# A change to a kernel

A Trainium2 kernel in raw Bass. Each change is traced through the code before it is run; then its result is given, and at the end why.

## The inputs

From the reference program:

~~~python
kernel_name = 'mk_rec_standalone_d1_rec_r8_1f0f46'
_drawn_inputs = setup_inputs
def setup_inputs(seed: int=0):
    np.random.seed(seed)
    _w = jnp.asarray
    def _rec_inputs():
        import jax
        import jax.numpy as jnp
        _rk = jax.random.key(seed)
        r_hist_items = -0.000161372 + 0.999968 * jax.random.normal(jax.random.fold_in(_rk, 1), (512, 200, 128), jnp.float32)
        r_hist_mask = jax.random.bernoulli(jax.random.fold_in(_rk, 2), 0.5013, (512, 200))
        r_hist_age_hours = jax.random.uniform(jax.random.fold_in(_rk, 3), (512, 200), jnp.float32, 0.0, 168)
        r_hist_popularity = jax.random.uniform(jax.random.fold_in(_rk, 4), (512, 200), jnp.float32, 0.0, 0.999999)
        return (r_hist_items, r_hist_mask, r_hist_age_hours, r_hist_popularity)
    r_hist_items, r_hist_mask, r_hist_age_hours, r_hist_popularity = _rec_inputs()
    def _L0_rec_setup():
        import jax, jax.numpy as jnp
        import numpy as np
        B, T, D = (512, 200, 128)
        K_SHORT = 5
        key = jax.random.key(seed)
        ks = jax.random.split(key, 8)
        hist_items = jax.random.normal(ks[0], (B, T, D), dtype=jnp.float32)
        hist_mask = jax.random.randint(ks[1], (B, T), 0, 2).astype(bool)
        hist_mask = hist_mask.at[:, 0].set(True)
        hist_age_hours = jax.random.uniform(ks[2], (B, T), dtype=jnp.float32) * 168.0
        hist_popularity = jax.random.uniform(ks[3], (B, T), dtype=jnp.float32)
        s = 1.0 / float(np.sqrt(D))
        Wq = jax.random.normal(ks[4], (D, D), dtype=jnp.float32) * s
        Wk = jax.random.normal(ks[5], (D, D), dtype=jnp.float32) * s
        Wv = jax.random.normal(ks[6], (D, D), dtype=jnp.float32) * s
        gate_w = jax.random.normal(ks[7], (1, 2), dtype=jnp.float32) * 0.5
        gate_b = jnp.zeros((1,), dtype=jnp.float32)
        ln_gamma = jnp.ones((D,), dtype=jnp.float32)
        ln_beta = jnp.zeros((D,), dtype=jnp.float32)
        decay_alpha = jnp.asarray(0.05, dtype=jnp.float32)
        return {'hist_items': hist_items, 'hist_mask': hist_mask, 'hist_age_hours': hist_age_hours, 'hist_popularity': hist_popularity, 'Wq': Wq, 'Wk': Wk, 'Wv': Wv, 'gate_w': gate_w, 'gate_b': gate_b, 'ln_gamma': ln_gamma, 'ln_beta': ln_beta, 'decay_alpha': decay_alpha}
    _L0_rec_all = _L0_rec_setup()
    _L0_rec_in = {k: v for k, v in _L0_rec_all.items() if k in ('Wq', 'Wk', 'Wv', 'gate_w', 'gate_b', 'ln_gamma', 'ln_beta', 'decay_alpha')}
    del _L0_rec_all
    return {'r_hist_items': r_hist_items, 'r_hist_mask': r_hist_mask, 'r_hist_age_hours': r_hist_age_hours, 'r_hist_popularity': r_hist_popularity, 'L0_rec_Wq': _L0_rec_in['Wq'], 'L0_rec_Wk': _L0_rec_in['Wk'], 'L0_rec_Wv': _L0_rec_in['Wv'], 'L0_rec_gate_w': _L0_rec_in['gate_w'], 'L0_rec_gate_b': _L0_rec_in['gate_b'], 'L0_rec_ln_gamma': _L0_rec_in['ln_gamma'], 'L0_rec_ln_beta': _L0_rec_in['ln_beta'], 'L0_rec_decay_alpha': _L0_rec_in['decay_alpha']}
def setup_inputs(seed=0):
    import zlib
    import numpy as np
    out = dict(_drawn_inputs(seed))
    spreads = {'L0_rec_ln_gamma': (1.0, 0.2), 'L0_rec_ln_beta': (0.0, 0.1)}
    factors = {'r_hist_popularity': 64.0, 'L0_rec_gate_w': 8.0}
    for name, (base, spread) in spreads.items():
        noise = np.random.default_rng([zlib.crc32(name.encode()), seed]).standard_normal(out[name].shape)
        drawn = base * np.exp(spread * noise) if base else spread * noise
        out[name] = jnp.asarray(drawn.astype(out[name].dtype))
    for name, factor in factors.items():
        out[name] = (out[name] * factor).astype(out[name].dtype)
    return out
~~~

## The kernel

This version passes the check below. Parts that the changes do not touch are left out, as marked.

~~~python
import concourse.bass as bass
from concourse import mybir
from concourse.alu_op_type import AluOpType as ALU
from contextlib import ExitStack
F32 = mybir.dt.float32
U8 = mybir.dt.uint8
I32 = mybir.dt.int32
U32 = mybir.dt.uint32
ACT = mybir.ActivationFunctionType
AX = mybir.AxisListType
NUSER, NITEM, D = 512, 200, 128
P = 128
LAST = 5
PU = 8
ROWS = NITEM // PU
TU = P // PU
NTILE = NUSER // TU
PAIR = 2
NPAIR = NTILE // PAIR
GP = 4
NGROUP = NPAIR // GP
SLOTS = 10
PROWS = PAIR * ROWS
CG = 4
LONE_ROW_AFTER = ROWS // 2 - CG
PUSERS = PAIR * TU
SLOTS_OF_GROUP = GP * PAIR
MEAN_AT = 2 * D
WX_BEHIND = 6
LEAD = 7
LAST_TILE = NTILE - 1
ROWS_AHEAD = 4
LAST_PAIR = NPAIR - 1
FIRST_LONE = NTILE - 2 * PAIR
FOLD_AFTER = {NTILE + 3: LAST_PAIR - 2, NTILE + 5: LAST_PAIR - 1, NTILE + 6: LAST_PAIR}
KEPT_AT, FIRST_KEPT = 8, 4
HALF = 12
LATE_PAIRS = 2
BIG, FLOOR, TINY = 3.0e38, -1.0e38, 1e-12
Q32 = 32
SCALE = float(D) ** -0.5
DOTS, DOTS_LAST = 17, 21
GPROD = ROWS - DOTS
POOL_IOTA = 6
POOL_CONSTANTS = 20
BLOCKS = P // Q32
GATE_STEP = 4
ST_AT = 2 * Q32
DVE_BANKS = 3
TAKEN_PARTS = {3: (0, 2), 4: (2, 4), 5: (4, LAST)}
GROUP_ROWS = GP * PROWS
POOL_OWN = 3
BUSY_SLOTS = 3
BUSY_FIRST, BUSY_LEAD, BUSY_LAST = 13, 4, {NTILE - 4: 2}
def build(nc, items, mask, age, pop, Wq, Wk, Wv, gate_w, gate_b, gamma, beta, decay_alpha, out):
    items_t = items.rearrange("u t d -> (u t d)").rearrange("(g p n) -> g p n", p=P, n=ROWS * D)
    items_rows = items.rearrange("u t d -> (u t) d")
    mask_t, age_t = (a.rearrange("u t -> (u t)").rearrange("(g j n) -> j g n", j=BLOCKS, n=Q32 * ROWS) for a in (mask, age))
    mask_n = mask.rearrange("(q u) t -> u q t", u=P)
    age_rows, pop_rows = (a.rearrange("u (t o) -> (u t) o", o=1) for a in (age, pop))
    ctx = ExitStack()
    with ctx:
        def sb(name, shape, dt=F32):
            return ctx.enter_context(nc.sbuf_tensor(name, shape, dt))
        def bank(name):
            return ctx.enter_context(nc.psum_tensor(name, [P, 512], F32))
        def sem(name):
            return ctx.enter_context(nc.semaphore(name))
        x = sb("x", [P, SLOTS, ROWS * D])
        wq, wk, wv = sb("wq", [P, D]), sb("wk", [P, D]), sb("wv", [P, D])
        wqk, wv_t = sb("wqk", [P, D]), sb("wv_t", [P, D])
        ident = sb("ident", [P, P])
        ones = sb("ones", [P, 1])
        own = sb("own", [P, TU])
        fold, fold_odd = sb("fold", [P, TU]), sb("fold_odd", [P, TU])
        own_rows = sb("own_rows", [P, CG * 2, TU])
        gam, bet = sb("gam", [P, D]), sb("bet", [P, D])
        gw, gb, da = sb("gw", [P, 2]), sb("gb", [P, 1]), sb("da", [P, 1])
        mask_s = sb("mask_s", [P, Q32 * ROWS], U8)
        hide_s = sb("hide_s", [P, Q32 * ROWS])
        mask_f = sb("mask_f", [P, NTILE, ROWS])
        mask_u = sb("mask_u", [P, NGROUP, NITEM], U8)
        decay_s = sb("decay_s", [P, Q32 * ROWS])
        hide = sb("hide", [P, NTILE * ROWS])
# ... lines 85 to 99 left out
        sums = sb("sums", [P, PAIR, D])
# ... lines 101 to 113 left out
        wx = sb("wx", [P, 2, PAIR, 2 * D])
# ... lines 115 to 118 left out
        vare, half, rstd = sb("vare", [P, 1]), sb("half", [P, 1]), sb("rstd", [P, 1])
# ... lines 120 to 123 left out
        ps_group = bank("ps_group")
# ... lines 125 to 137 left out
        pool_setup, dve_setup, act_setup = sem("pool_setup"), sem("dve_setup"), sem("act_setup")
        wqk_done, wqk_ready = sem("wqk_done"), sem("wqk_ready")
        wv_turned, wv_ready = sem("wv_turned"), sem("wv_ready")
        sp_exp_in, sp_exp, sp_ln_in, sp_ln, alpha_ready, decay_exp = (
            sem("sp_exp_in"), sem("sp_exp"), sem("sp_ln_in"), sem("sp_ln"), sem("alpha_ready"), sem("decay_exp"))
# ... lines 143 to 150 left out
        cnt_ready, cnt_spread, rcnt_rows_ready = sem("cnt_ready"), sem("cnt_spread"), sem("rcnt_rows_ready")
        mean_done, mean_copied = sem("mean_done"), sem("mean_copied")
        query_done, query_ready = sem("query_done"), sem("query_ready")
        gprod_ready = sem("gprod_ready")
        dots_done, gsums_done = sem("dots_done"), sem("gsums_done")
        kept_ready, pmax_ready, pmax_turned = sem("kept_ready"), sem("pmax_ready"), sem("pmax_turned")
        numax_ready, nmax_ready = sem("numax_ready"), sem("nmax_ready")
        exp_done, pblk_ready, last_block_ready = sem("exp_done"), sem("pblk_ready"), sem("last_block_ready")
        wx_done, wx_copied, wx_folded = sem("wx_done"), sem("wx_copied"), sem("wx_folded")
        wsum_ready, den_done, rden_ready, scale_ready = (
            sem("wsum_ready"), sem("den_done"), sem("rden_ready"), sem("scale_ready"))
        att_t_ready, long_done = sem("att_t_ready"), sem("long_done")
        user_ready, bn_ready, mv_ready, var_ready = sem("user_ready"), sem("bn_ready"), sem("mv_ready"), sem("var_ready")
        rstd_ready, centred_ready, y_ready = sem("rstd_ready"), sem("centred_ready"), sem("y_ready")
        dve_passed = sem("dve_passed")
        y_stored = sem("y_stored")
        block = ctx.enter_context(nc.Block())
        def steps(step, last_step, first=0):
            for s in range(first, last_step + 1):
                step(s // GP, s % GP)
        def slots(slot, first=0):
            for n in range(first, NTILE + WX_BEHIND + 3):
                slot(n)
        def tile(n):
            return 0 <= n < NTILE
        def query_slot(n):
            return n if n < LEAD else n + 1
        def dots_of(n):
            return DOTS_LAST if n == LAST_TILE else DOTS
        def masked_blocks(n):
            return n + 1 if n < PAIR else n // PAIR + PAIR
        def weighted_blocks(n):
            return n // PAIR + 1 if n < FIRST_LONE else FIRST_LONE // PAIR + 1 + n - FIRST_LONE
        def at(s, t):
            return (s * PAIR + t) % SLOTS
        def x_parts(n):
            return ((0, HALF), (HALF, ROWS)) if n == 0 else ((0, ROWS),)
        def x_wait(n, part):
            tiles = [m for m in range(n % SLOTS, n + 1, SLOTS) if len(x_parts(m)) > part]
            return (x_loaded if part == 0 else x_rest)[n % SLOTS], 16 * len(tiles)
        def has(s, back, n=NPAIR):
            return 0 <= s - back < n
        def sum_bank(s, t):
            return ps_acc[2 * (s * PAIR + t) % 3]
        def wx_bank(s, t):
            return ps_acc[(2 * (s * PAIR + t + WX_BEHIND) + 1) % 3]
        def mean_cols(s, t):
            return sum_bank(s, t)[:, MEAN_AT:MEAN_AT + TU]
        def rows(i, a, b):
            return x[:, i, a * D:b * D].rearrange("p (r d) -> p r d", d=D)
        @block.sync
        def _(sp):
            def store(q):
                sp.wait_ge(y_ready, q + 1)
                sp.dma_start(out[bass.ds(q * P, P), :], y[:, bass.ds(q, 1), :].rearrange("p q d -> p (q d)")
                             ).then_inc(y_stored, 16)
            def load(n):
                i = n % SLOTS
                if n >= SLOTS:
                    sp.wait_ge(wx_done, n - SLOTS + 1)
                for (a, b), loaded in zip(x_parts(n), (x_loaded, x_rest)):
                    sp.dma_start(x[:, i, a * D:b * D], items_t[n, :, a * D:b * D]).then_inc(loaded[i], 16)
            for j in range(BLOCKS // 2):
                sp.dma_start(mask_s[j * Q32:(j + 1) * Q32, :], mask_t[j, :, :]).then_inc(ld_mask_s, 16)
            load(0)
            for dst, src in ((wq, Wq), (wk, Wk)):
                sp.dma_start(dst[:, :], src).then_inc(ld_weights, 16)
            sp.dma_start(mask_u[:, :, :], mask_n).then_inc(ld_mask_u, 16)
            load(1)
            load(2)
            for j in range(BLOCKS):
                sp.dma_start(decay_s[j * Q32:(j + 1) * Q32, :], age_t[j, :, :]).then_inc(ld_age_s, 16)
            load(3)
            load(4)
            sp.dma_start(wv[:, :], Wv).then_inc(ld_wv, 16)
            load(5)
            sp.dma_start(gw[:, :], gate_w.broadcast_to([P, 2])).then_inc(ld_small, 16)
            sp.dma_start(gb[:, :], gate_b.unsqueeze(0).broadcast_to([P, 1])).then_inc(ld_small, 16)
            load(6)
            for dst, src in ((gam, gamma), (bet, beta)):
                sp.dma_start(dst[:, :], src.unsqueeze(0).broadcast_to([P, D])).then_inc(ld_norm, 16)
            for n in range(7, NTILE):
                load(n)
            for q in range(NGROUP):
                store(q)
            sp.wait_ge(y_stored, 16 * NGROUP)
        @block.gpsimd
        def _(pool):
            made = [0]
            def link(ins):
                made[0] += 1
                ins.then_inc(pool_setup, 1)
                pool.wait_ge(pool_setup, made[0])
            def select(ap, op, pattern, base, mult, fill):
                link(nc.gpsimd.affine_select(out=ap, in_=ap, compare_op=op, fill=fill, base=base,
                                             pattern=pattern, channel_multiplier=mult))
            def build_mblk(n, tiles=PAIR):
                s, t = divmod(n, PAIR)
                if n >= 2 * PAIR:
                    pool.wait_ge(sum_done, n - 2 * PAIR + tiles)
                nc.gpsimd.tensor_tensor(mblk[:, s % 2, t:t + tiles, :, :].rearrange("p t r u -> p (t r) u"),
                                        own[:, :].unsqueeze(1).broadcast_to([P, tiles * ROWS, TU]),
                                        mask_f[:, n:n + tiles, :].rearrange("p t r -> p (t r)").unsqueeze(2).broadcast_to(
                                            [P, tiles * ROWS, TU]), ALU.mult).then_inc(mblk_ready, 1)
            def build_pblk(n, tiles=PAIR):
                s, t = divmod(n, PAIR)
# ... lines 257 to 259 left out
                nc.gpsimd.tensor_tensor(pblk[:, s % 2, t:t + tiles, :, :].rearrange("p t r u -> p (t r) u"),
                                        own[:, :].unsqueeze(1).broadcast_to([P, tiles * ROWS, TU]),
                                        ex[:, t:t + tiles, :].rearrange("p t r -> p (t r)").unsqueeze(2).broadcast_to(
                                            [P, tiles * ROWS, TU]), ALU.mult).then_inc(pblk_ready, 1)
            def products(n):
                s, t = divmod(n, PAIR)
                pool.wait_ge(query_ready, s * PAIR + t + 1)
                if has(s, 1):
                    pool.wait_ge(gsums_done, (s - 1) * PAIR + t + 1)
                k = ROWS - dots_of(n)
                nc.gpsimd.tensor_tensor(gprod[:, t, 0:k * D].rearrange("p (r d) -> p r d", d=D), rows(at(s, t), ROWS - k, ROWS),
                                        query[:, s % 2, t, :].unsqueeze(1).broadcast_to([P, k, D]),
                                        ALU.mult).then_inc(gprod_ready, 1)
            def inverse_deviation(q):
                pool.wait_ge(var_ready, q + 1)
                nc.gpsimd.tensor_tensor(rstd[:, :], vare[:, :], half[:, :], ALU.pow).then_inc(rstd_ready, 1)
            link(nc.gpsimd.memset(own[:, :], 1.0))
            select(own[:, :], ALU.is_ge, [[-PU, TU]], 0, 1, 0.0)
            select(own[:, :], ALU.is_ge, [[PU, TU]], PU - 1, -1, 0.0)
            link(nc.gpsimd.tensor_copy(own_rows[:, :, :], own[:, :].unsqueeze(1).broadcast_to([P, CG * 2, TU])))
            link(nc.gpsimd.iota(user0[:, :], [[NITEM * P, NGROUP]], base=0, channel_multiplier=NITEM,
                                allow_small_or_imprecise_dtypes=True))
            link(nc.gpsimd.iota(pos[:, :, :], [[0, NGROUP], [1, LAST]], base=0, channel_multiplier=0,
                                allow_small_or_imprecise_dtypes=True))
            assert made[0] == POOL_IOTA
            link(nc.gpsimd.memset(fold[:, :], 0.0))
            for c in range(CG):
                select(fold[:, :], ALU.not_equal, [[-1, TU]], -32 * c, 1, 1.0)
            link(nc.gpsimd.memset(fold_odd[:, :], 0.0))
            for c in range(CG):
                select(fold_odd[:, :], ALU.not_equal, [[-1, TU]], -32 * c - TU, 1, 1.0)
            link(nc.gpsimd.memset(ident[:, :], 0.0))
            select(ident[:, :], ALU.not_equal, [[-1, P]], 0, 1, 1.0)
            link(nc.gpsimd.memset(ones[:, :], 1.0))
            link(nc.gpsimd.memset(half[:, :], -0.5))
            pool.wait_ge(mask_ready, 1)
            build_mblk(0, 1)
            build_mblk(1, 1)
            def add_decay():
                pool.wait_ge(hidden_ready, 1)
                pool.wait_ge(decay_ln, 1)
                nc.gpsimd.tensor_tensor(hide_s[:, :], hide_s[:, :], decay_s[:, :], ALU.add).then_inc(hide_added, 1)
            def gather(g):
                if has(g, 2):
                    pool.wait_ge(short_done, g - 1)
                nc.gpsimd.indirect_dma_start(
                    out=taken[:, g % 2, :, :].rearrange("p i d -> p (i d)"), out_offset=None, in_=items_rows,
                    in_offset=bass.IndirectOffsetOnAxis(ap=first_row[:, g:g + 1], axis=0)).then_inc(gathered, 16)
            def slot(n):
                g, i = divmod(n, SLOTS_OF_GROUP)
                w = n - WX_BEHIND + 1
                if w == LAST_TILE - 1:
                    build_pblk(w, 1)
                elif tile(w) and w % PAIR == 0 and w < FIRST_LONE:
                    build_pblk(w)
                if i == 0 and has(g, 2, NGROUP):
                    inverse_deviation(g - 2)
                if tile(n + 2) and n % PAIR == 0:
                    build_mblk(n + 2)
                if n == 2:
                    add_decay()
                if tile(n) and query_slot(n) == n:
                    products(n)
                if tile(n - 1) and query_slot(n - 1) == n:
                    products(n - 1)
                if n == NTILE:
# ... lines 326 to 333 left out
                    gather(0)
                if i == 6 and 0 < g < NGROUP:
                    gather(g)
            def gather_context(j):
                q, (dst, src) = j // 2, ((pop_taken, pop_rows), (age_taken, age_rows))[j % 2]
                nc.gpsimd.indirect_dma_start(
                    out=dst[:, q, :], out_offset=None, in_=src,
                    in_offset=bass.IndirectOffsetOnAxis(ap=first_row[:, q:q + 1], axis=0)).then_inc(last_gathered, 16)
            slots(slot)
            assert made[0] == POOL_CONSTANTS
        @block.tensor
        def _(pe):
            def sum_rows(dst, blk, s, t, col, loaded=()):
                for m in range(ROWS):
                    for a, part_loaded, count in loaded:
                        if a == m:
                            pe.wait_ge(part_loaded, count)
                    c = 32 * ((m + col) % CG)
                    ins = nc.tensor.matmul(dst[c:c + TU, 0:D], blk[:, s % 2, t, m, :], x[:, at(s, t), m * D:(m + 1) * D],
                                           start=(m < CG), stop=(m >= ROWS - CG))
                return ins
            def sum_row_pairs(dst, blk, s, t, col):
                for j in range(ROWS // 2):
                    c, m = 32 * ((j + col) % CG), 2 * j
                    nc.tensor.matmul(dst[c:c + 2 * TU, 0:2 * D], blk[:, s % 2, t, m:m + 2, :].rearrange("p r u -> p (r u)"),
                                     x[:, at(s, t), m * D:(m + 2) * D],
                                     start=(j < CG), stop=(j >= ROWS // 2 - CG and j != LONE_ROW_AFTER))
                c, m = 32 * ((LONE_ROW_AFTER + col) % CG), ROWS - 1
                return nc.tensor.matmul(dst[c:c + TU, 0:D], blk[:, s % 2, t, m, :], x[:, at(s, t), m * D:(m + 1) * D],
                                        start=False, stop=True)
            def keep_busy(dst, count):
                turned = own_rows[:, :, :].rearrange("p c u -> p (c u)")
                for _ in range(count):
                    nc.tensor.matmul(dst, turned, turned, start=True, stop=True)
            def make_mean(s, t):
                pe.wait_ge(sum_copied, s * PAIR + t + 1)
                nc.tensor.matmul(mean_cols(s, t), sums[:, t, :], fold[:, :], start=True, stop=True).then_inc(mean_done, 1)
            def make_query(s, t):
                pe.wait_ge(mean_copied, s * PAIR + t + 1)
                if not has(s, 1):
                    pe.wait_ge(wqk_ready, 1)
                if has(s, 1):
                    pe.wait_ge(dots_done, (s - 1) * PAIR + t + 1)
                nc.tensor.matmul(c_query[t], mean_p[:, t, :, :].rearrange("p u c -> p (u c)"), wqk[:, :],
                                 start=True, stop=True).then_inc(query_done, 1)
            def fold_pair(s):
                g, c = s // GP, PUSERS * (s % GP)
                if s % GP == 0:
                    if has(g, 1):
                        pe.wait_ge(att_t_ready, g)
                    else:
                        pe.wait_ge(wv_ready, 1)
                for t in range(PAIR):
                    pe.wait_ge(wx_copied, s * PAIR + t + 1)
                    users = ps_group[:, c + t * TU:c + (t + 1) * TU]
                    nc.tensor.matmul(users, wx[:, s % 2, t, 0:D], fold[:, :], start=True, stop=False)
                    ins = nc.tensor.matmul(users, wx[:, s % 2, t, D:2 * D], fold_odd[:, :], start=False, stop=True)
                ins.then_inc(wx_folded, 1)
            def masked_sums(n):
                s, t = divmod(n, PAIR)
                loaded = [(a, *x_wait(n, j)) for j, (a, b) in enumerate(x_parts(n))]
                pe.wait_ge(mblk_ready, masked_blocks(n))
                if n > WX_BEHIND + 1:
                    pe.wait_ge(wx_copied, n - WX_BEHIND - 1)
                sum_rows(sum_bank(s, t), mblk, s, t, 0, loaded).then_inc(sum_done, 1)
            def weighted_sums(n):
                s, t = divmod(n, PAIR)
                if n > 2:
                    pe.wait_ge(wx_copied, n - 2)
                if tile(n + WX_BEHIND - 1):
                    pe.wait_ge(mean_copied, n + WX_BEHIND)
                keep_busy(wx_bank(s, t)[:, 3 * D:4 * D], BUSY_LAST.get(n, 0))
                if n == LAST_TILE:
                    pe.wait_ge(last_block_ready, 1)
                else:
                    pe.wait_ge(pblk_ready, weighted_blocks(n))
                sum_row_pairs(wx_bank(s, t), pblk, s, t, 1).then_inc(wx_done, 1)
            def sum_weights(g):
                pe.wait_ge(wsum_ready, g)
                if g == NGROUP:
                    pe.wait_ge(short_copied, g)
                if g == 1:
                    pe.wait_ge(gate_ready, 1)
                nc.tensor.matmul(ps_fin[:, 0:1], wsum_blk[:, :, :].rearrange("p t u -> p (t u)"), ones[:, :],
                                 start=True, stop=True).then_inc(den_done, 1)
            def make_short(q):
                pe.wait_ge(taken_scaled, (q + 1) * LAST)
                if has(q, 1):
                    pe.wait_ge(user_ready, q)
                for i in range(LAST):
                    ins = nc.tensor.matmul(short_v, ident[:, :], taken[:, q % 2, i, :], start=(i == 0), stop=(i == LAST - 1))
                ins.then_inc(short_done, 1)
            def make_long(g):
                pe.wait_ge(short_copied, g)
                pe.wait_ge(rden_ready, g)
                pe.wait_ge(att_t_ready, g)
                nc.tensor.matmul(ps_fin[:, 256:384], att_t[:, :], wv_t[:, :], start=True, stop=True).then_inc(long_done, 1)
            def slot(n):
                g, i = divmod(n, SLOTS_OF_GROUP)
                w = n - WX_BEHIND
                if tile(n):
                    masked_sums(n)
                if n == 0:
                    pe.wait_ge(ld_weights, 32)
                    nc.tensor.matmul(ps_group[:, 0:D], wq[:, :], wk[:, :], start=True, stop=True).then_inc(wqk_done, 1)
                early = n < 2 * WX_BEHIND
                if early and tile(n - 1) and query_slot(n - 1) == n:
                    make_query(*divmod(n - 1, PAIR))
                if tile(w):
                    weighted_sums(w)
                if n == NTILE + 1:
                    make_short(NGROUP - 1)
                if w == LAST_TILE:
                    sum_weights(g)
                if not early and tile(n - 1) and query_slot(n - 1) == n:
                    make_query(*divmod(n - 1, PAIR))
                if tile(n):
                    make_mean(*divmod(n, PAIR))
                if tile(n) and query_slot(n) == n:
                    make_query(*divmod(n, PAIR))
                if n <= NTILE and tile(w - 1) and w % PAIR == 0:
                    fold_pair(w // PAIR - 1)
                if n in FOLD_AFTER:
                    fold_pair(FOLD_AFTER[n])
                if i == 4 and 0 < g < NGROUP:
                    sum_weights(g)
                if i == 6 and 0 < g < NGROUP:
                    pe.wait_ge(rden_ready, g)
                    make_short(g - 1)
                if i == 7 and 0 < g:
                    make_long(g)
                if n <= BUSY_SLOTS:
                    keep_busy(ps_group[:, D:2 * D], BUSY_LEAD)
                if n == 5:
                    pe.wait_ge(ld_wv, 16)
                    nc.tensor.transpose(ps_group[:, 0:D], wv[:, :], ident[:, :]).then_inc(wv_turned, 1)
            pe.wait_ge(pool_setup, POOL_OWN + 1)
            keep_busy(ps_group[:, D:2 * D], BUSY_FIRST)
            pe.wait_ge(pool_setup, POOL_CONSTANTS)
            pe.wait_ge(cnt_ready, 1)
            nc.tensor.matmul(ps_fin[:, 0:NTILE], own_rows[:, :, :].rearrange("p c u -> p (c u)"), cnt_p[:, :],
                             start=True, stop=True).then_inc(cnt_spread, 1)
            pe.wait_ge(dve_setup, DVE_BANKS)
            slots(slot)
        @block.scalar
        def _(act):
            def sum_products(n, a, b):
                s, t = divmod(n, PAIR)
                if a == 0:
                    if has(s, 2):
                        act.wait_ge(kept_ready, s - 1)
                    act.wait_ge(gprod_ready, s * PAIR + t + 1)
                for r in range(a, b):
                    src = gprod[:, t, r * D:(r + 1) * D]
                    at_row = dots_of(n) + r
                    ins = nc.scalar.activation(src, src, ACT.Copy, accum_out=score[:, s % 2, t, at_row:at_row + 1])
                if b == ROWS - dots_of(n):
                    ins.then_inc(gsums_done, 1)
            def copy_sums(n):
                s, t = divmod(n, PAIR)
                act.wait_ge(sum_done, s * PAIR + t + 1)
                if has(s, 1):
                    act.wait_ge(mean_done, (s - 1) * PAIR + t + 1)
                nc.scalar.activation(sums[:, t, :], sum_bank(s, t)[:, 0:D], ACT.Copy,
                                     scale=rcnt_rows[:, bass.ds(s * PAIR + t, 1)]).then_inc(sum_copied, 1)
            def copy_weighted(n):
                s, t = divmod(n, PAIR)
                if has(s, 2):
                    act.wait_ge(wx_folded, s - 1)
                act.wait_ge(wx_done, s * PAIR + t + 1)
                nc.scalar.activation(wx[:, s % 2, t, :], wx_bank(s, t)[:, 0:2 * D], ACT.Copy).then_inc(wx_copied, 1)
            def copy_mean(n):
                s, t = divmod(n, PAIR)
                act.wait_ge(mean_done, s * PAIR + t + 1)
                nc.scalar.activation(mean_p[:, t, :, :], mean_cols(s, t).unsqueeze(2).broadcast_to([P, TU, PU]), ACT.Copy
                                     ).then_inc(mean_copied, 1)
            def copy_query(n):
                s, t = divmod(n, PAIR)
                act.wait_ge(query_done, s * PAIR + t + 1)
                if has(s, 2):
                    act.wait_ge(gprod_ready, (s - 2) * PAIR + t + 1)
                nc.scalar.activation(query[:, s % 2, t, :], c_query[t], ACT.Copy).then_inc(query_ready, 1)
            def exponential(n):
                s, t = divmod(n, PAIR)
                act.wait_ge(nmax_ready, s + 1 + (t if s == LAST_PAIR else 0))
                if has(s, 1):
                    act.wait_ge(pblk_ready, weighted_blocks((s - 1) * PAIR + t))
                if s % GP == 0 and has(s, 1) and t == 0:
                    act.wait_ge(wsum_ready, s // GP)
                i = (s % GP) * PAIR + t
                nc.scalar.activation(ex[:, t, :], kept[:, s % 2, t, 0:ROWS], ACT.Exp, bias=nmax_p[:, s % 2, t:t + 1],
                                     accum_out=wsum[:, i:i + 1]).then_inc(exp_done, 1)
            def log_decay():
                act.wait_ge(alpha_ready, 1)
                act.wait_ge(ld_age_s, 16 * BLOCKS)
                nc.scalar.activation(decay_s[:, :], decay_s[:, :], ACT.Exp, scale=soft[:, 5:6]).then_inc(decay_exp, 1)
                act.wait_ge(decay_exp, 1)
                act.wait_ge(tiny_ready, 1)
                nc.scalar.activation(decay_s[:, :], decay_s[:, :], ACT.Ln, bias=tiny[:, :]).then_inc(decay_ln, 1)
            def scale_taken(q, a, b):
                if a == 0:
                    act.wait_ge(gathered, q * 16 + 16)
                    act.wait_ge(gate_ready, 1)
                for i in range(a, b):
                    row = taken[:, q % 2, i, :]
                    nc.scalar.activation(row, row, ACT.Copy, scale=lw[:, bass.ds(q, 1), i]).then_inc(taken_scaled, 1)
            def copy_short(q):
                act.wait_ge(short_done, q + 1)
                if has(q, 1):
                    act.wait_ge(user_ready, q)
                nc.scalar.activation(short[:, :], short_v, ACT.Copy).then_inc(short_copied, 1)
            def exp_gate():
                act.wait_ge(gate_in, 1)
                nc.scalar.activation(st_v[:, 10:12, :], st_v[:, 8:10, :], ACT.Exp).then_inc(gate_exp, 1)
            def copy_att(g):
                act.wait_ge(wx_folded, g * GP)
                nc.scalar.activation(att_t[:, :], ps_group[:, 0:P], ACT.Copy).then_inc(att_t_ready, 1)
            def lead_slot(n):
                copy_sums(n)
                copy_mean(n)
                copy_query(n)
                if n == 2:
                    log_decay()
                if n == 2 * PAIR:
                    exponential(0)
                    exponential(1)
                if tile(n - 1):
                    sum_products(n - 1, 0, GPROD)
            def slot(n):
                w = n - WX_BEHIND - 1
                if n < LEAD:
                    lead_slot(n)
                    return
                if n == NTILE + 1:
                    sum_products(n - 3, ROWS_AHEAD, GPROD)
                    exponential(n - 5)
                    exponential(n - 4)
                if n == NTILE + 2:
                    copy_short(NGROUP - 1)
                    sum_products(LAST_TILE, 0, ROWS - DOTS_LAST)
                if n == NTILE + 3:
                    exponential(LAST_TILE - 1)
                if n == NTILE + 5:
                    exponential(LAST_TILE)
                if tile(w) and n != NTILE + 2:
                    copy_weighted(w)
                if n >= SLOTS_OF_GROUP and n % SLOTS_OF_GROUP == SLOTS_OF_GROUP - 1:
                    copy_att(n // SLOTS_OF_GROUP)
                if tile(n - 1) and query_slot(n - 1) == n:
                    copy_mean(n - 1)
                if n > LEAD + 1 and n <= NTILE and tile(n - 3):
                    sum_products(n - 3, ROWS_AHEAD, GPROD)
                if n > SLOTS_OF_GROUP and n % SLOTS_OF_GROUP == SLOTS_OF_GROUP - 1 and n < NTILE:
                    copy_short(n // SLOTS_OF_GROUP - 1)
                if n % PAIR == 1 and n <= NTILE:
                    exponential(n - 5)
                    exponential(n - 4)
                if tile(n):
                    copy_sums(n)
                g, i = divmod(n, SLOTS_OF_GROUP)
                if 0 < g < NGROUP and i in TAKEN_PARTS:
                    scale_taken(g - 1, *TAKEN_PARTS[i])
                if n == NTILE:
                    scale_taken(NGROUP - 1, 0, LAST)
                if n == NTILE + 1:
                    copy_weighted(w + 1)
                elif n > LEAD and tile(n - 2):
                    sum_products(n - 2, 0, ROWS_AHEAD)
                if tile(n - 1) and query_slot(n - 1) == n:
                    copy_query(n - 1)
                if n == PAIR * GATE_STEP + 2:
                    exp_gate()
            for j in range(BLOCKS // 2, BLOCKS):
                act.dma_start(mask_s[j * Q32:(j + 1) * Q32, :], mask_t[j, :, :]).then_inc(ld_mask_s, 16)
            act.dma_start(da[:, :], decay_alpha.unsqueeze(0).broadcast_to([P, 1])).then_inc(ld_alpha, 16)
            nc.scalar.preload_act_table_set("natural_log_exp_and_others")
            act.wait_ge(sp_exp_in, 1)
            nc.scalar.activation(soft[:, 1:2], soft[:, 0:1], ACT.Exp).then_inc(sp_exp, 1)
            act.wait_ge(sp_ln_in, 1)
            nc.scalar.activation(soft[:, 3:4], soft[:, 2:3], ACT.Ln).then_inc(sp_ln, 1)
            act.wait_ge(rcnt_rows_ready, 1)
            slots(slot)
        @block.vector
        def _(dve):
            made = [0]
            def link(ins):
                made[0] += 1
                ins.then_inc(dve_setup, 1)
                dve.wait_ge(dve_setup, made[0])
            V = nc.vector
            CNT, LOW, FIRST, DEN, RDEN, SPOP, T0, Z, ZNEG, ZABS, EZNEG, EZABS, GATE = (st_v[:, n, :] for n in range(13))
            RDEN_S, SAGE, T1, Z_S, GDIV = (st[:, n, :] for n in range(5))
            def setup_mask():
                dve.wait_ge(ld_mask_s, 16 * BLOCKS)
                link(V.tensor_copy(hide_s[:, :], mask_s[:, :]))
                V.transpose(mask_f[:, :, :].rearrange("p g r -> p r g"),
                            hide_s[:, :].rearrange("p (q r) -> p r q", r=ROWS)).then_inc(mask_ready, 1)
            def setup_counts():
                dve.wait_ge(mask_ready, 1)
                V.tensor_reduce(cnt_p[:, :], mask_f[:, :, :], AX.X, ALU.add).then_inc(cnt_ready, 1)
            def setup_hidden():
                V.tensor_scalar(hide_s[:, :], hide_s[:, :], -1.0, BIG, ALU.add, ALU.mult).then_inc(hidden_ready, 1)
            def setup_inverse_counts():
                dve.wait_ge(cnt_spread, 1)
                link(V.tensor_scalar(cnt_rows[:, :], ps_fin[:, 0:NTILE], 1e-6, None, ALU.add))
                V.reciprocal(rcnt_rows[:, :], cnt_rows[:, :]).then_inc(rcnt_rows_ready, 1)
            def setup_first_rows():
# ... lines 641 to 644 left out
                link(V.tensor_scalar(FIRST, LOW, 0.0, None, ALU.max))
                dve.wait_ge(pool_setup, POOL_IOTA)
                V.tensor_tensor(first_row[:, :], FIRST, user0[:, :], ALU.add).then_inc(rows_ready, 1)
            def setup_wqk():
                dve.wait_ge(wqk_done, 1)
                V.tensor_scalar(wqk[:, :], ps_group[:, 0:D], SCALE, None, ALU.mult).then_inc(wqk_ready, 1)
            def setup_wv():
                dve.wait_ge(wv_turned, 1)
                V.tensor_copy(wv_t[:, :], ps_group[:, 0:D]).then_inc(wv_ready, 1)
            def setup_alpha():
                dve.wait_ge(ld_alpha, 16)
# ... lines 656 to 663 left out
            def setup_hide():
                dve.wait_ge(hide_added, 1)
                link(V.transpose(hide[:, :].rearrange("p (g r) -> p r g", r=ROWS),
                                 hide_s[:, :].rearrange("p (q r) -> p r q", r=ROWS)))
            def setup_valid():
                link(V.tensor_scalar(DEN, CNT, float(LAST), None, ALU.min))
                link(V.reciprocal(RDEN, DEN))
                link(V.reciprocal(RDEN_S, DEN))
                link(V.tensor_tensor(pos[:, :, :], pos[:, :, :], FIRST.unsqueeze(2).broadcast_to([P, NGROUP, LAST]), ALU.add))
                link(V.tensor_tensor(valid_v, pos[:, :, :], CNT.unsqueeze(2).broadcast_to([P, NGROUP, LAST]), ALU.is_lt))
# ... lines 674 to 698 left out
            def group_hide(g):
                link(V.tensor_copy(hide_v, hide[:, g * GROUP_ROWS:(g + 1) * GROUP_ROWS]))
            def part(s, t):
                return (slice(0, PAIR), s + 1) if t is None else (slice(t, t + 1), s + 1 + t)
# ... lines 703 to 711 left out
            def partition_max(s, t=None):
                tiles, n = part(s, t)
                dve.wait_ge(kept_ready, n)
                V.tensor_reduce(pmax[:, tiles], kept[:, s % 2, tiles, :], AX.X, ALU.max
                                ).then_inc(pmax_ready, 1)
            def turn_max(s, t=None):
                tiles, n = part(s, t)
                dve.wait_ge(pmax_ready, n)
                V.transpose(pmax_t[:, :], pmax[:, :]).then_inc(pmax_turned, 1)
            def user_max(s, t=None):
                tiles, n = part(s, t)
                dve.wait_ge(pmax_turned, n)
                V.tensor_reduce(numax[:, :], pmax_t[:, :].rearrange("p (u c) -> p u c", c=PU), AX.X, ALU.max, negate=True
                                ).then_inc(numax_ready, 1)
            def turn_user_max(s, t=None):
                tiles, n = part(s, t)
                dve.wait_ge(numax_ready, n)
                if t == 1:
                    dve.wait_ge(exp_done, s * PAIR + 1)
                V.transpose(nmax_p[:, s % 2, :].rearrange("p (u c) -> p u c", c=PU),
                            numax[:, :].unsqueeze(2).broadcast_to([P, Q32 // PU, PU])).then_inc(nmax_ready, 1)
# ... lines 733 to 743 left out
            def last_block():
                dve.wait_ge(exp_done, NTILE)
                dve.wait_ge(wx_done, NTILE - 2 * PAIR)
                V.tensor_tensor(pblk[:, LAST_PAIR % 2, PAIR - 1, :, :], own_v.unsqueeze(1).broadcast_to([P, ROWS, TU]),
                                ex[:, PAIR - 1, :].unsqueeze(2).broadcast_to([P, ROWS, TU]), ALU.mult
                                ).then_inc(last_block_ready, 1)
            def lay_out_sums(s):
                dve.wait_ge(exp_done, (s - 1) * PAIR)
                V.tensor_tensor(wsum_blk[:, :, :], own_v.unsqueeze(1).broadcast_to([P, GP * PAIR, TU]),
                                wsum[:, :].unsqueeze(2).broadcast_to([P, GP * PAIR, TU]), ALU.mult
                                ).then_inc(wsum_ready, 1)
            def dots(s, k, t, a, b):
# ... lines 756 to 761 left out
                if a < b == dots_of(s * PAIR + t):
                    ins.then_inc(dots_done, 1)
            def finish_scales(g):
                dve.wait_ge(den_done, g)
                V.reciprocal(rden_v, ps_fin[:, 0:1]).then_inc(rden_ready, 1)
                dve.wait_ge(rden_ready, g)
                V.tensor_tensor(long_scale[:, :], rden_v, stay_[:, bass.ds(g - 1, 1)], ALU.mult
                                ).then_inc(scale_ready, 1)
            def finish_user(g):
                dve.wait_ge(long_done, g)
                dve.wait_ge(scale_ready, g)
                V.scalar_tensor_tensor(out=user_v, in0=ps_fin[:, 256:384], scalar=long_scale[:, :],
                                       in1=short[:, :], op0=ALU.mult, op1=ALU.add).then_inc(user_ready, 1)
            def finish_stats(g):
                dve.wait_ge(user_ready, g)
                V.bn_stats(bn[:, :], user_v).then_inc(bn_ready, 1)
            def finish_moments(g):
                dve.wait_ge(bn_ready, g)
                dve.sem_inc(dve_passed, 1)
                V.bn_aggr(mv[:, :], bn[:, :]).then_inc(mv_ready, 1)
            def finish_variance(g):
                dve.wait_ge(mv_ready, g)
                V.tensor_scalar(vare[:, :], mv[:, 1:2], 1e-5, None, ALU.add).then_inc(var_ready, 1)
            def finish_centre(g):
                dve.wait_ge(mv_ready, g)
                V.scalar_tensor_tensor(out=user_v, in0=user_v, scalar=mv[:, 0:1], in1=gam[:, :],
                                       op0=ALU.subtract, op1=ALU.mult).then_inc(centred_ready, 1)
            def finish_scale(g):
                dve.wait_ge(rstd_ready, g)
                dve.wait_ge(centred_ready, g)
                V.scalar_tensor_tensor(out=y[:, bass.ds(g - 1, 1), :].rearrange("p q d -> p (q d)"), in0=user_v,
                                       scalar=rstd[:, :], in1=bet[:, :], op0=ALU.mult, op1=ALU.add
                                       ).then_inc(y_ready, 1)
# ... lines 795 to 839 left out
            assert made[0] == DVE_BANKS
            dve.wait_ge(pool_setup, POOL_OWN)
            link(V.tensor_copy(own_v, own[:, :]))
            link(V.memset(pmax[:, :], 0.0))
# ... lines 844 to 856 left out
def kernel(**inputs):
# ... lines 858 to 864 left out
    for name in names:
        a = _np.ascontiguousarray(inputs[name])
        arrays[f"in_{name}_dram"] = a
        args.append(nc.dram_tensor(f"in_{name}_dram", a.shape, mybir.dt.from_np(a.dtype), kind="ExternalInput").ap())
    out = nc.dram_tensor("out_dram", (NUSER, D), F32, kind="ExternalOutput").ap()
# ... lines 870 to 873 left out
~~~

## The check

Each version is built for the chip and then run in the instruction-level simulator with its race detector on. The run must end, and the outputs must be finite and agree with the reference within bounds. A version can fail by a data race, a semaphore race, a deadlock, NaN or inf, wrong values, a read of memory that it has not written, or a refusal by the build. The simulator fills memory that was never written with NaN and refuses most reads of bytes that still belong to an earlier tile.

## Change 1, to the kernel above

~~~diff
--- before.py
+++ after.py
@@ -43,6 +43,8 @@
 GPROD = ROWS - DOTS
 POOL_IOTA = 6
 POOL_CONSTANTS = 20
+POOL_SPREAD = 23
+HALVES = GP // PAIR
 BLOCKS = P // Q32
 GATE_STEP = 4
 ST_AT = 2 * Q32
@@ -50,7 +52,6 @@
 TAKEN_PARTS = {3: (0, 2), 4: (2, 4), 5: (4, LAST)}
 GROUP_ROWS = GP * PROWS
 POOL_OWN = 3
-BUSY_SLOTS = 3
 BUSY_FIRST, BUSY_LEAD, BUSY_LAST = 13, 4, {NTILE - 4: 2}
 def build(nc, items, mask, age, pop, Wq, Wk, Wv, gate_w, gate_b, gamma, beta, decay_alpha, out):
     items_t = items.rearrange("u t d -> (u t d)").rearrange("(g p n) -> g p n", p=P, n=ROWS * D)
@@ -72,7 +73,10 @@
         ident = sb("ident", [P, P])
         ones = sb("ones", [P, 1])
         own = sb("own", [P, TU])
-        fold, fold_odd = sb("fold", [P, TU]), sb("fold_odd", [P, TU])
+        fold_z, fold_odd_z = sb("fold_z", [P, 3 * TU]), sb("fold_odd_z", [P, 3 * TU])
+        fold, fold_odd = fold_z[:, TU:2 * TU], fold_odd_z[:, TU:2 * TU]
+        gather_users = sb("gather_users", [P, HALVES, PAIR, TU])
+        att_half = sb("att_half", [P, HALVES, D])
         own_rows = sb("own_rows", [P, CG * 2, TU])
         gam, bet = sb("gam", [P, D]), sb("bet", [P, D])
         gw, gb, da = sb("gw", [P, 2]), sb("gb", [P, 1]), sb("da", [P, 1])
@@ -157,6 +161,7 @@
         numax_ready, nmax_ready = sem("numax_ready"), sem("nmax_ready")
         exp_done, pblk_ready, last_block_ready = sem("exp_done"), sem("pblk_ready"), sem("last_block_ready")
         wx_done, wx_copied, wx_folded = sem("wx_done"), sem("wx_copied"), sem("wx_folded")
+        half_copied, att_turned = sem("half_copied"), sem("att_turned")
         wsum_ready, den_done, rden_ready, scale_ready = (
             sem("wsum_ready"), sem("den_done"), sem("rden_ready"), sem("scale_ready"))
         att_t_ready, long_done = sem("att_t_ready"), sem("long_done")
@@ -282,12 +287,12 @@
             link(nc.gpsimd.iota(pos[:, :, :], [[0, NGROUP], [1, LAST]], base=0, channel_multiplier=0,
                                 allow_small_or_imprecise_dtypes=True))
             assert made[0] == POOL_IOTA
-            link(nc.gpsimd.memset(fold[:, :], 0.0))
+            link(nc.gpsimd.memset(fold_z[:, :], 0.0))
+            link(nc.gpsimd.memset(fold_odd_z[:, :], 0.0))
             for c in range(CG):
-                select(fold[:, :], ALU.not_equal, [[-1, TU]], -32 * c, 1, 1.0)
-            link(nc.gpsimd.memset(fold_odd[:, :], 0.0))
+                select(fold, ALU.not_equal, [[-1, TU]], -32 * c, 1, 1.0)
             for c in range(CG):
-                select(fold_odd[:, :], ALU.not_equal, [[-1, TU]], -32 * c - TU, 1, 1.0)
+                select(fold_odd, ALU.not_equal, [[-1, TU]], -32 * c - TU, 1, 1.0)
             link(nc.gpsimd.memset(ident[:, :], 0.0))
             select(ident[:, :], ALU.not_equal, [[-1, P]], 0, 1, 1.0)
             link(nc.gpsimd.memset(ones[:, :], 1.0))
@@ -295,6 +300,9 @@
             pool.wait_ge(mask_ready, 1)
             build_mblk(0, 1)
             build_mblk(1, 1)
+            link(nc.gpsimd.memset(gather_users[:, :, :, :], 0.0))
+            for h in range(PAIR):
+                select(gather_users[:, :, :, :], ALU.not_equal, [[-TU, HALVES], [-2 * 2 * TU, PAIR], [-1, TU]], -2 * TU * h, 1, 1.0)
             def add_decay():
                 pool.wait_ge(hidden_ready, 1)
                 pool.wait_ge(decay_ln, 1)
@@ -340,7 +348,7 @@
                     out=dst[:, q, :], out_offset=None, in_=src,
                     in_offset=bass.IndirectOffsetOnAxis(ap=first_row[:, q:q + 1], axis=0)).then_inc(last_gathered, 16)
             slots(slot)
-            assert made[0] == POOL_CONSTANTS
+            assert made[0] == POOL_SPREAD
         @block.tensor
         def _(pe):
             def sum_rows(dst, blk, s, t, col, loaded=()):
@@ -367,7 +375,7 @@
                     nc.tensor.matmul(dst, turned, turned, start=True, stop=True)
             def make_mean(s, t):
                 pe.wait_ge(sum_copied, s * PAIR + t + 1)
-                nc.tensor.matmul(mean_cols(s, t), sums[:, t, :], fold[:, :], start=True, stop=True).then_inc(mean_done, 1)
+                nc.tensor.matmul(mean_cols(s, t), sums[:, t, :], fold, start=True, stop=True).then_inc(mean_done, 1)
             def make_query(s, t):
                 pe.wait_ge(mean_copied, s * PAIR + t + 1)
                 if not has(s, 1):
@@ -377,18 +385,30 @@
                 nc.tensor.matmul(c_query[t], mean_p[:, t, :, :].rearrange("p u c -> p (u c)"), wqk[:, :],
                                  start=True, stop=True).then_inc(query_done, 1)
             def fold_pair(s):
-                g, c = s // GP, PUSERS * (s % GP)
-                if s % GP == 0:
-                    if has(g, 1):
-                        pe.wait_ge(att_t_ready, g)
+                half, b = s // PAIR, s % PAIR
+                at_d = 2 * D + D * (half % HALVES)
+                if half > 0:
+                    pe.wait_ge(half_copied, half)
+                if b == 0 and s % GP == 0:
+                    if has(s // GP, 1):
+                        pe.wait_ge(att_t_ready, s // GP)
                     else:
                         pe.wait_ge(wv_ready, 1)
                 for t in range(PAIR):
                     pe.wait_ge(wx_copied, s * PAIR + t + 1)
-                    users = ps_group[:, c + t * TU:c + (t + 1) * TU]
-                    nc.tensor.matmul(users, wx[:, s % 2, t, 0:D], fold[:, :], start=True, stop=False)
-                    ins = nc.tensor.matmul(users, wx[:, s % 2, t, D:2 * D], fold_odd[:, :], start=False, stop=True)
+                    for h, weights in enumerate((fold_z, fold_odd_z)):
+                        c = 2 * TU * (PAIR * t + h)
+                        ins = nc.tensor.matmul(ps_group[c:c + 2 * TU, at_d:at_d + D], weights[:, TU - b * TU:3 * TU - b * TU],
+                                               wx[:, s % 2, t, h * D:(h + 1) * D], start=(b == 0), stop=(b == 1))
                 ins.then_inc(wx_folded, 1)
+            def turn_half(half):
+                c = half % HALVES * PAIR * PUSERS
+                pe.wait_ge(half_copied, half + 1)
+                if half == 0:
+                    pe.wait_ge(pool_setup, POOL_SPREAD)
+                nc.tensor.matmul(ps_group[:, c:c + PAIR * PUSERS], att_half[:, half % HALVES, :],
+                                 gather_users[:, :, :, :].rearrange("p b t u -> p (b t u)"), start=True, stop=True
+                                 ).then_inc(att_turned, 1)
             def masked_sums(n):
                 s, t = divmod(n, PAIR)
                 loaded = [(a, *x_wait(n, j)) for j, (a, b) in enumerate(x_parts(n))]
@@ -433,6 +453,9 @@
                 w = n - WX_BEHIND
                 if tile(n):
                     masked_sums(n)
+                if i == SLOTS_OF_GROUP - 1 and 0 < g < NGROUP:
+                    turn_half((g - 1) * HALVES)
+                    turn_half((g - 1) * HALVES + 1)
                 if n == 0:
                     pe.wait_ge(ld_weights, 32)
                     nc.tensor.matmul(ps_group[:, 0:D], wq[:, :], wk[:, :], start=True, stop=True).then_inc(wqk_done, 1)
@@ -455,6 +478,10 @@
                     fold_pair(w // PAIR - 1)
                 if n in FOLD_AFTER:
                     fold_pair(FOLD_AFTER[n])
+                if n == NTILE + 5:
+                    turn_half(HALVES * (NGROUP - 1))
+                if n == NTILE + 6:
+                    turn_half(HALVES * NGROUP - 1)
                 if i == 4 and 0 < g < NGROUP:
                     sum_weights(g)
                 if i == 6 and 0 < g < NGROUP:
@@ -462,7 +489,7 @@
                     make_short(g - 1)
                 if i == 7 and 0 < g:
                     make_long(g)
-                if n <= BUSY_SLOTS:
+                if n <= 5:
                     keep_busy(ps_group[:, D:2 * D], BUSY_LEAD)
                 if n == 5:
                     pe.wait_ge(ld_wv, 16)
@@ -546,8 +573,14 @@
                 act.wait_ge(gate_in, 1)
                 nc.scalar.activation(st_v[:, 10:12, :], st_v[:, 8:10, :], ACT.Exp).then_inc(gate_exp, 1)
             def copy_att(g):
-                act.wait_ge(wx_folded, g * GP)
+                act.wait_ge(att_turned, g * HALVES)
                 nc.scalar.activation(att_t[:, :], ps_group[:, 0:P], ACT.Copy).then_inc(att_t_ready, 1)
+            def copy_half(half):
+                at_d = 2 * D + D * (half % HALVES)
+                if half >= HALVES:
+                    act.wait_ge(att_turned, half - HALVES + 1)
+                act.wait_ge(wx_folded, (half + 1) * PAIR)
+                nc.scalar.activation(att_half[:, half % HALVES, :], ps_group[:, at_d:at_d + D], ACT.Copy).then_inc(half_copied, 1)
             def lead_slot(n):
                 copy_sums(n)
                 copy_mean(n)
@@ -574,11 +607,15 @@
                 if n == NTILE + 3:
                     exponential(LAST_TILE - 1)
                 if n == NTILE + 5:
+                    copy_half(HALVES * NGROUP - 2)
                     exponential(LAST_TILE)
                 if tile(w) and n != NTILE + 2:
                     copy_weighted(w)
-                if n >= SLOTS_OF_GROUP and n % SLOTS_OF_GROUP == SLOTS_OF_GROUP - 1:
-                    copy_att(n // SLOTS_OF_GROUP)
+                if n > LEAD and n % (2 * PAIR) == 2 * PAIR - 1 and n <= NTILE:
+                    copy_half(n // (2 * PAIR) - 2)
+                if n == NTILE + 7:
+                    copy_half(HALVES * NGROUP - 1)
+                    copy_att(NGROUP)
                 if tile(n - 1) and query_slot(n - 1) == n:
                     copy_mean(n - 1)
                 if n > LEAD + 1 and n <= NTILE and tile(n - 3):
@@ -590,6 +627,8 @@
                     exponential(n - 4)
                 if tile(n):
                     copy_sums(n)
+                if SLOTS_OF_GROUP < n < NTILE and n % SLOTS_OF_GROUP == SLOTS_OF_GROUP - 1:
+                    copy_att(n // SLOTS_OF_GROUP)
                 g, i = divmod(n, SLOTS_OF_GROUP)
                 if 0 < g < NGROUP and i in TAKEN_PARTS:
                     scale_taken(g - 1, *TAKEN_PARTS[i])
~~~

### Trace

1. The hunks, in order.
 - Constants: `POOL_SPREAD = 23`, `HALVES = 2`; `BUSY_SLOTS` is removed.
 - SBUF: `fold_z` and `fold_odd_z` [128,48], with `fold`/`fold_odd` as their columns 16:32; `gather_users` [128,2,2,16]; `att_half` [128,2,128].
 - Semaphores `half_copied` and `att_turned`.
 - Pool: two wide memsets, selects on the views, and three late links for `gather_users`.
 - PE: `make_mean` takes `fold` directly. `fold_pair` writes `ps_group[c:c+32, at_d:at_d+128]`, its groups spanning two pairs. `turn_half` writes `ps_group[:, 0:64]` or `[:, 64:128]`, called at i==7 and at n==37, 38. Busy matmuls run up to n=5.
 - ACT: `copy_att` waits on `att_turned` and moves later in the slot; `copy_half` is new.

2. Pool counts. `own` makes 3 links, `own_rows` 4, the two iotas 6. `fold_z` and `fold_odd_z` make 8, eight selects 16, `ident` 18, `ones` 19 and `half` 20. That equals `POOL_CONSTANTS`, which PE awaits before its slots. The `gather_users` memset and two selects reach 23, matching the final assert and the wait in `turn_half(0)`. The fold bytes are complete at 16.

3. Weights and layout of `fold_pair`. For b=0 the slice is 16:48, so fold occupies the first 16 columns and zeros the next 16. For b=1 it is 0:32, zeros then fold. Output quadrants are c = 32*(2t+h) = 0, 32, 64, 96, each a legal column position. Pair b should end in rows c+16b..c+16b+15. The moving operand has 128 columns, and `at_d` is 256 or 384, ending at 512 within the bank. Both operands are SBUF tensors and the output is PSUM.

4. Does `gather_users` undo that layout? The select value is p - 16b - 64t - u - 32h, zero at p = 32(2t+h)+16b+u, for h=0 and h=1. So output column 32b+16t+u sums both halves of the row pair. With c = 64*(half%2), this is the column order the old `fold_pair` produced. The arithmetic is right.

5. The busy matmuls at n=4 and 5 write `ps_group[:, 128:256]`. DVE reads `ps_group` for `wqk` after `wqk_done`, and `make_query(0)` waits `wqk_ready` in slot 0 before the first in-slot `keep_busy`. The `wv` transpose comes after the n=5 busy matmuls, with no later one in slot 6. The first fold, at n=8, waits `wv_ready`. No bank conflict arises.

6. Can PE and ACT block each other in the first group? PE folds pair s at n = 8+2s: n=8, 10, 12, 14 for s=0..3. ACT runs `copy_half(0)` at n=11, needing `wx_folded` 2 from PE n=10. `fold_pair(2)` at n=12 needs `half_copied` 1. ACT n=15 runs `copy_half(1)`, needing `wx_folded` 4 from PE n=14. PE n=15 performs `masked_sums(15)`, then `turn_half(0)` and `turn_half(1)`, needing `half_copied` 1 and 2. ACT then needs `sum_done` 16 for `copy_sums(15)`, already issued, and `att_turned` 2 for `copy_att(1)`. PE `make_mean(15)` needs `sum_copied` 16, which precedes `copy_att`. `make_long(1)` comes later with `att_t_ready` 1. No cycle.

7. Reuse in the middle. `copy_half(2)` at n=19 waits `att_turned` 1 before replacing `att_half[:,0]`. `fold_pair(4)` at n=16 waits `half_copied` 2 and `att_t_ready` 1, so both ACT readers of the bank are finished before PE writes. `turn_half(2)`, `(3)` run at n=23 and `(4)`, `(5)` at n=31.

8. End counts. `copy_half(6)` is first in ACT's n=37 work that waits on folds; it needs `wx_folded` 14 from PE n=35 and `att_turned` 5. `fold_pair(14)` needs `half_copied` 7. `fold_pair(15)` at n=38 needs `wx_copied` 32 from ACT n=38. `turn_half(7)` needs `half_copied` 8 from ACT n=39, where `copy_att(4)` then needs 8 turns. `slots` runs through n=40, so all of these exist and the waits close.

9. Does any `start=True` matmul in `ps_group` fall between b=0 and b=1 of one half? The Trainium skill's PSUM page states that such a matmul clears the written bits of the whole 2 KiB bank over the quadrants it writes, leaving the data, and that a later matmul without it overwrites where the bit is clear. PE matmuls run in program order, so the program order decides.
 - n=15: pairs 2 and 3 were folded at n=12, 14; pair 4 starts at n=16. The turns are between halves.
 - n=23: pair 7 was folded at n=22, pair 8 starts at n=24. Clean.
 - n=31: pair 11 at n=30, pair 12 at n=32. Clean.
 - Half 6: pair 12 at n=32 and pair 13 at n=35, with no printed `ps_group` matmul between them.
 - Half 7: pair 14 is `FOLD_AFTER[37]` and pair 15 is `FOLD_AFTER[38]`.

10. Slot 37 in detail. The code first runs `if n in FOLD_AFTER: fold_pair(FOLD_AFTER[n])`, then `if n == NTILE + 5: turn_half(HALVES * (NGROUP - 1))`. Hence `fold_pair(14)`, with b=0 and `start=True, stop=False`, fills columns 384:512 of all four quadrants and sets their bits. `turn_half(6)` then writes `ps_group[:, 0:64]` with `start=True`. Its stationary operand has 128 columns, so it covers all four quadrants and clears every bit of the bank, columns 384:512 included. It sets bits again only on columns 0:64.

11. Slot 38: `fold_pair(15)` has b=1, `start=False`. The bits in 384:512 are clear, so all 32 rows of each quadrant are overwritten. Rows c..c+15 use the zero columns of `fold_z[:, 0:32]` and become 0; rows c+16..c+31 hold pair 15. Pair 14's weighted sums are lost. `copy_half(7)` copies those zeros and `turn_half(7)` places them in attention columns 64..95.

12. Could another wait restore the data? `half_copied` 7 only shows that half 6 was copied; nothing copies half 7 before n=39. The 32 users of pair 14 get a long-term attention of zero, leaving only the short part before normalisation. That stays finite, and the error is large.

13. Forecast: the semaphores are expected to terminate, and accesses to the shared bank appear ordered. The certain fault is the clear by `turn_half(6)` between `fold_pair(14)` and `fold_pair(15)`, which happens on every schedule because it is PE program order. The likely report is finite wrong outputs for pair 14's users. The undisclosed bank placement of `short_v` does not affect this.

Verdict before the run: it gives wrong values (chance of passing: 4 in 100).

### Result

The version failed with a data race.

~~~text
PsumBankConflict: PSUM bank conflict (core 0): PE WRITE(ps_group) and the earlier Activation READ(ps_group) both use PSUM bank 6, partitions 0-31, and nothing orders them: the earlier instruction is Activation instruction #177 and engine PE is only synchronized with Activation instructions through #170.
Prior Instruction I-2527 : ACT Activation wait:S[wx_folded]>=4 out=[dt.float32@att_half_set+128:[[256, 128], [1, 128]]] in=[dt.float32@ps_group_set+384:[[512, 128], [1, 128]], 0, 1, 0] func=ActivationFunctionType.Copy  update:S[half_copied]++1
Current Instruction I-1166 :  PE Matmult wait:S[pool_setup]>=23 out=[dt.float32@ps_group_set:[[512, 128], [1, 64]]] in=[dt.float32@gather_users_set:[[64, 128], [1, 64]], dt.float32@att_half_set:[[256, 128], [1, 128]]] start_tensor_calc=True stop_tensor_calc=True tile_size=(128, 128) tile_position=(0, 0)  update:S[att_turned]++1
~~~

## Trying a fix

The message's PE write is `turn_half(0)`, known by `pool_setup` 23. Its Activation read, #177, is `copy_half(1)`: `wx_folded` 4, `ps_group` columns from 384. Both use bank 6, partitions 0-31. `turn_half(0)` waits `half_copied` only up to 1, so in slot 15 it may write while `copy_half(1)` still reads; the 2 is first awaited by `turn_half(1)`, afterwards. Disjoint columns do not separate accesses to one bank. The added slot call sets this off, again in slots 23 and 31. A repair can await `half_copied` at `g * HALVES` before both turns; placed in the slot, it leaves `turn_half(6)`, which cannot await half 7, alone. The clear in steps 9 to 11 remains, so `turn_half(6)` must also precede `fold_pair(14)`.

~~~diff
--- before.py
+++ after.py
@@ -455,4 +455,5 @@
                     masked_sums(n)
                 if i == SLOTS_OF_GROUP - 1 and 0 < g < NGROUP:
+                    pe.wait_ge(half_copied, g * HALVES)
                     turn_half((g - 1) * HALVES)
                     turn_half((g - 1) * HALVES + 1)
@@ -477,8 +478,8 @@
                 if n <= NTILE and tile(w - 1) and w % PAIR == 0:
                     fold_pair(w // PAIR - 1)
+                if n == NTILE + 5:
+                    turn_half(HALVES * (NGROUP - 1))
                 if n in FOLD_AFTER:
                     fold_pair(FOLD_AFTER[n])
-                if n == NTILE + 5:
-                    turn_half(HALVES * (NGROUP - 1))
                 if n == NTILE + 6:
                     turn_half(HALVES * NGROUP - 1)
~~~

In slots 15, 23 and 31 both copies of a group now finish before either turn writes the bank. `turn_half(1)` already awaited that count before any later PE work, so no new cycle arises. In slot 37 `fold_pair(14)` itself awaits `half_copied` 7, so moving the turn ahead adds no dependence, and pair 15 then finds its bits set. Columns 0:64 keep their data through the later clears. The remaining risk is a conflict with left-out placements, such as `short_v`; passing is likely. Chance of passing: 88 in 100.

The patched version passed the check.

The run confirms that both edits together pass the check; neither was run alone, and the patched version was not run on a chip. The first edit cures the reported race and gives up only the overlap of a group's first turn with its second copy. That `turn_half(6)` had to leave its place between the last two folds rests on steps 9 to 11, since no run reported wrong values. The "must" above is too strict: by the printed waits, turning half 6 in slot 38, after a wait for `half_copied` 8, would also keep it out of the open half (not run). The printed turns show no further place to mend.

## Why change 1 failed

The rule that decides the race is in the Trainium skill's PSUM page: two engines must not use one bank and quadrant at once, whatever the columns. On a chip an overlap raises `PSUM_COLLISION`, and the page reports colliding reads returning wrong data, so a chip run could be harmed (not run). Before the change ACT read `ps_group` by that name only in `copy_att`, after all four pairs of a group were folded, and the next group's first fold waited for `att_t_ready`.

The trace in hindsight. Step 6 listed the turns' waits and tested them only for a cycle. It did not ask which ACT read may still be running when the first turn's count has arrived. The printed `turn_half` and `copy_half` would have shown it. Step 7 checked the ACT readers only before `fold_pair(4)`, and listed the turns at n=23 and n=31 without their neighbouring copies. Step 13's "accesses to the shared bank appear ordered" is therefore false, and the report that it called likely was not the one that came.

Steps 9 to 11 hold on recount: `turn_half(6)` between `fold_pair(14)` and `fold_pair(15)` clears the bits of pair 14's partial sums. The race stopped the run long before slot 37, so no run showed this second fault.

To carry over. When a change makes several stages share one PSUM bank, check each engine's reads and writes there against every other engine's reads and writes in the same bank and quadrant, disjoint columns included. A wait on the copy that supplies the write's operand does not cover a later copy out of the same bank.
